# A change to a kernel

A Trainium2 kernel in Tile for eight cores. Each change is traced through the code before it is run; then its result is given, and at the end why.

## The inputs

From the reference program:

~~~python
kernel_name = 'mk_perceiver_d1_seqx_r2_6fbb17'
~~~

The reference program's inputs, by name, type and shape, before any split over the cores:

~~~text
x: bfloat16 [4, 128, 512]
ctx_1024: bfloat16 [4, 2048, 512]
L0_xattn_w_proj: bfloat16 [512, 512]
L0_xattn_b_proj: bfloat16 [512]
L0_attn_norm_w: bfloat16 [512]
L0_attn_W_in: bfloat16 [512, 192]
L0_attn_b_in: bfloat16 [192]
L0_attn_W_x: bfloat16 [64, 64]
L0_attn_b_x: bfloat16 [64]
L0_attn_W_dt: bfloat16 [64, 64]
L0_attn_b_dt: bfloat16 [64]
L0_attn_W_out: bfloat16 [64, 512]
L0_attn_b_out: bfloat16 [512]
L0_ffn_gate_w: bfloat16 [8, 512]
L0_ffn_gate_bias: bfloat16 [8]
L0_ffn_w1: bfloat16 [8, 512, 512]
L0_ffn_w3: bfloat16 [8, 512, 512]
L0_ffn_w2: bfloat16 [8, 512, 512]
L0_ffn_sw1: bfloat16 [1024, 512]
L0_ffn_sw3: bfloat16 [1024, 512]
L0_ffn_sw2: bfloat16 [512, 1024]
~~~

## The kernel

This version passes the check below. Lines that stand in the diff are not repeated here, as marked.

~~~python
import concourse.bass as bass
from concourse import mybir
from concourse.masks import make_identity
BF, F32 = mybir.dt.bfloat16, mybir.dt.float32
AF = mybir.ActivationFunctionType
ALU = mybir.AluOpType
G8 = [list(range(8))]
CB = ("core_a", "core_b")
C8 = ("core_a", "core_b", "hbm")
def input_shard_spec():
    return {
        "x": (CB, None, None),
        "ctx_1024": (CB, None, "hbm"),
        "L0_ffn_w1": (C8, None, None),
        "L0_ffn_w3": (C8, None, None),
        "L0_ffn_w2": (C8, None, None),
        "L0_ffn_sw1": ("hbm", None),
        "L0_ffn_sw3": ("hbm", None),
        "L0_ffn_sw2": (None, "hbm"),
    }
def kernel(tc, ins, outs):
    nc = tc.nc
    x, ctx = ins["x"], ins["ctx_1024"]
    pid = nc.partition_id()
    half = pid % 2
    SC = float(32.0 ** -0.5)
# ... lines 27 to 37 stand in the diff
                                in_=ctx[0, p * 512:(p + 1) * 512, :].rearrange("(c p) d -> p c d", p=128))
        winT = T([128, 1, 512], BF, "winT")
# ... lines 40 to 236 stand in the diff
                        nc.tensor.matmul(ps[:, i, :], lhsT=wT[n][:, c, i * 128:(i + 1) * 128], rhs=x3[:, :, c, :],
                                         start=(c == 0), stop=(c == 3))
            ss = T([128, 4, 128], BF, "ss")
# ... lines 240 to 286 stand in the diff
                                         start=(c == 0), stop=(c == 3))
# ... lines 288 to 318 stand in the diff
~~~

## The check

Each version is built for the chip and then run in the instruction-level simulator with its race detector on. The run must end, and the outputs must be finite and agree with the reference within bounds. A version can fail by a data race, a semaphore race, a deadlock, NaN or inf, wrong values, a read of memory that it has not written, or a refusal by the build. The simulator fills memory that was never written with NaN and refuses most reads of bytes that still belong to an earlier tile. Tile gives a tile its slot at its first write; tiles of one tag take their slots in the order in which the code first writes them, while other ready work may be reordered; a deadlock over slots is found when the kernel is built.

## Change 1, to the kernel above

~~~diff
--- before.py
+++ after.py
@@ -27,11 +27,13 @@
     with tc.sbuf_pool(name="w", bufs=1) as wp, tc.psum_pool(name="psM", bufs=1) as psM:
         def T(shape, dt, name):
             return wp.tile(shape, dt, name=name)
+        ident = T([128, 128], BF, "ident")
+        make_identity(nc, ident[:])
         xt = T([128, 512], BF, "xt")
         nc.scalar.dma_start(out=xt[:], in_=x[0, :, :])
         kT = T([128, 2, 2048], BF, "kT")
-        for p in range(4):
-            nc.sync.dma_start_transpose(out=kT[:, :, p * 512:(p + 1) * 512], in_=ctx[0, p * 512:(p + 1) * 512, :])
+        for a, b in ((0, 512), (512, 1024), (1024, 2048)):
+            nc.sync.dma_start_transpose(out=kT[:, :, a:b], in_=ctx[0, a:b, :])
         vn = T([128, 16, 256], BF, "vn")
         for p in range(4):
             nc.gpsimd.dma_start(out=vn[:, 4 * p:4 * p + 4, :],
@@ -40,197 +42,306 @@
         nc.sync.dma_start_transpose(out=winT[:], in_=ins["L0_attn_W_in"][:, 0:128])
         wpT = T([128, 4, 512], BF, "wpT")
         nc.sync.dma_start_transpose(out=wpT[:], in_=ins["L0_xattn_w_proj"][:, :])
-        names = ("sw1", "sw3", "w1", "w3", "w2", "sw2")
         wT = {}
-        for n in names:
+        for n in ("sw1", "sw3", "w1", "w3", "w2", "sw2"):
             wT[n] = T([128, 4, 512], BF, n + "T")
             src = ins["L0_ffn_" + n]
             src = src[0, :, :] if n[0] == "w" else src[:, :]
             nc.sync.dma_start_transpose(out=wT[n][:], in_=src)
-        wg = T([128, 4, 64], BF, "wg")
-        nc.gpsimd.dma_start(out=wg[:], in_=ins["L0_attn_W_in"][:, 128:192].rearrange("(c p) f -> p c f", p=128))
-        wxd = T([128, 64], BF, "wxd")
-        nc.gpsimd.dma_start(out=wxd[0:64, :], in_=ins["L0_attn_W_x"][:, :])
-        nc.gpsimd.dma_start(out=wxd[64:128, :], in_=ins["L0_attn_W_dt"][:, :])
-        wdt0 = T([64, 64], BF, "wdt0")
-        nc.gpsimd.dma_start(out=wdt0[:], in_=ins["L0_attn_W_dt"][:, :])
-        nw = T([128, 4], BF, "nw")
-        nc.gpsimd.dma_start(out=nw[:], in_=ins["L0_attn_norm_w"][:].rearrange("(c p) -> p c", p=128))
-        binc = T([64, 3], BF, "binc")
-        nc.gpsimd.dma_start(out=binc[:], in_=ins["L0_attn_b_in"][:].rearrange("(c p) -> p c", p=64))
-        bxd = T([64, 2], BF, "bxd")
-        nc.gpsimd.dma_start(out=bxd[:, 0:1], in_=ins["L0_attn_b_x"][:].rearrange("(p c) -> p c", c=1))
-        nc.gpsimd.dma_start(out=bxd[:, 1:2], in_=ins["L0_attn_b_dt"][:].rearrange("(p c) -> p c", c=1))
-        wor = T([64, 512], BF, "wor")
-        nc.gpsimd.dma_start(out=wor[:], in_=ins["L0_attn_W_out"][:, :])
-        woA = T([65, 512], BF, "woA")
-        nc.gpsimd.dma_start(out=woA[64:65, :], in_=ins["L0_attn_b_out"][:].rearrange("(o d) -> o d", o=1))
-        gwn = T([8, 512], BF, "gwn")
-        nc.gpsimd.dma_start(out=gwn[:], in_=ins["L0_ffn_gate_w"][:, :])
-        gbb = T([64, 8], BF, "gbb")
-        nc.gpsimd.dma_start(out=gbb[:], in_=ins["L0_ffn_gate_bias"][:].partition_broadcast(64))
-        bpb = T([128, 512], BF, "bpb")
-        nc.gpsimd.dma_start(out=bpb[:], in_=ins["L0_xattn_b_proj"][:].partition_broadcast(128))
-        idd = T([128, 256], BF, "idd")
-        make_identity(nc, idd[:, 0:128])
-        nc.gpsimd.tensor_copy(idd[:, 128:256], idd[:, 0:128])
-        ident = idd[:, 0:128]
-        perm = T([128, 128], BF, "perm")
-        nc.vector.tensor_copy(perm[:], idd[:, bass.ds(half * 64, 128)])
-        eps5 = T([128, 1], F32, "eps5")
-        nc.vector.memset(eps5[:], 1e-5)
-        ec = T([128, 8], F32, "ec")
-        nc.vector.memset(ec[:], 2.718281828459045)
+        epsP = T([128, 2], F32, "epsP")
+        nc.vector.memset(epsP[:, 0:1], 1e-5)
+        nc.vector.memset(epsP[:, 1:2], 1e-13)
         mh = T([128, 2], F32, "mh")
         nc.vector.memset(mh[:], -0.5)
-        va = T([128, 16, 8, 33], BF, "va")
-        nc.gpsimd.memset(va[:, :, :, 32:33], 1.0)
         qbd = T([128, 2, 4, 128], BF, "qbd")
         nc.vector.memset(qbd[:], 0.0)
-        yT = T([65, 128], BF, "yT")
-        nc.vector.memset(yT[64:65, :], 1.0)
+        va = T([128, 16, 8, 33], BF, "va")
+        nc.vector.memset(va[:, :, :, 32:33], 1.0)
         st = T([128, 6], F32, "st")
         mv = T([128, 2], F32, "mv")
         nc.vector.bn_stats(st[:], xt[:])
         nc.vector.bn_aggr(mv[:], st[:])
-        lnv = T([128, 1], F32, "lnv")
-        nc.scalar.activation(lnv[:], mv[:, 1:2], AF.Ln, bias=eps5[:])
         rs = T([128, 1], F32, "rs")
-        nc.scalar.activation(rs[:], lnv[:], AF.Exp, scale=-0.5)
+        nc.gpsimd.scalar_tensor_tensor(rs[:], epsP[:, 0:1], mv[:, 1:2], mh[:, 0:1], ALU.add, ALU.pow)
         xq = T([128, 256], BF, "xq")
         nc.vector.tensor_scalar(xq[:], xt[:, bass.ds(half * 256, 256)], mv[:, 0:1], rs[:], ALU.subtract, ALU.mult)
         for g in range(2):
-            tq = psM.tile([128, 128], BF, name="tq", tag=("m2" if g else "m"))
-            nc.tensor.transpose(tq[:], xq[:, g * 128:(g + 1) * 128], ident)
+            tq = psM.tile([128, 128], BF, name="tq", tag="b%d" % (1 + g))
+            nc.tensor.transpose(tq[:], xq[:, g * 128:(g + 1) * 128], ident[:])
             for h in range(4):
                 eng = nc.vector.tensor_copy if h % 2 else nc.scalar.copy
                 eng(qbd[32 * h:32 * h + 32, g, h, :], tq[32 * h:32 * h + 32, :])
         for p in range(4):
             nc.vector.tensor_copy(va[:, 4 * p:4 * p + 4, :, 0:32],
                                   vn[:, 4 * p:4 * p + 4, :].rearrange("p c (h d) -> p c h d", h=8))
-        with tc.psum_pool(name="psS", bufs=3) as psS:
-            O = psM.tile([128, 8, 33], F32, name="O", tag="m")
+        gq = nc.gpsimd
+        wg = T([128, 4, 64], BF, "wg")
+        gq.dma_start(out=wg[:], in_=ins["L0_attn_W_in"][:, 128:192].rearrange("(c p) f -> p c f", p=128))
+        wxd = T([128, 64], BF, "wxd")
+        gq.dma_start(out=wxd[0:64, :], in_=ins["L0_attn_W_x"][:, :])
+        gq.dma_start(out=wxd[64:128, :], in_=ins["L0_attn_W_dt"][:, :])
+        nw = T([128, 4], BF, "nw")
+        gq.dma_start(out=nw[:], in_=ins["L0_attn_norm_w"][:].rearrange("(c p) -> p c", p=128))
+        wpn = T([128, 4, 512], BF, "wpn")
+        gq.dma_start(out=wpn[:], in_=ins["L0_xattn_w_proj"][:, :].rearrange("(c p) e -> p c e", p=128))
+        bpb = T([128, 512], BF, "bpb")
+        gq.dma_start(out=bpb[:], in_=ins["L0_xattn_b_proj"][:].partition_broadcast(128))
+        binu = T([128, 1], BF, "binu")
+        gq.dma_start(out=binu[:], in_=ins["L0_attn_b_in"][0:128].rearrange("(p c) -> p c", c=1))
+        brw = T([1, 192], BF, "brw")
+        gq.dma_start(out=brw[:, 0:64], in_=ins["L0_attn_b_x"][:].rearrange("(o d) -> o d", o=1))
+        gq.dma_start(out=brw[:, 64:128], in_=ins["L0_attn_b_dt"][:].rearrange("(o d) -> o d", o=1))
+        gq.dma_start(out=brw[:, 128:192], in_=ins["L0_attn_b_in"][128:192].rearrange("(o d) -> o d", o=1))
+        wor = T([65, 512], BF, "wor")
+        gq.dma_start(out=wor[0:64, :], in_=ins["L0_attn_W_out"][:, :])
+        gq.dma_start(out=wor[64:65, :], in_=ins["L0_attn_b_out"][:].rearrange("(o d) -> o d", o=1))
+        gwn = T([8, 512], BF, "gwn")
+        gq.dma_start(out=gwn[:], in_=ins["L0_ffn_gate_w"][:, :])
+        gbb = T([128, 8], BF, "gbb")
+        gq.dma_start(out=gbb[:], in_=ins["L0_ffn_gate_bias"][:].partition_broadcast(128))
+        def scores(sc, c, stop=True):
+            for g in range(2):
+                nc.tensor.matmul(sc[:, g * 512:(g + 1) * 512], lhsT=kT[:, g, c * 128:(c + 1) * 128],
+                                 rhs=qbd[:, g, :, :].rearrange("p h t -> p (h t)"), start=True, stop=stop)
+        def pv(O, P, c):
+            for h in range(8):
+                nc.tensor.matmul(O[:, h, :], lhsT=P[:, h * 128:(h + 1) * 128], rhs=va[:, c, h, :],
+                                 start=(c == 0 and h == 0), stop=(c == 15), skip_group_check=True)
+        On = T([128, 8, 32], BF, "On")
+        rec = T([128, 8, 1], F32, "rec")
+        def normalise(O):
+            nc.vector.reciprocal(rec[:], O[:, :, 32:33])
+            nc.vector.tensor_tensor(On[:], O[:, :, 0:32], rec[:].to_broadcast([128, 8, 32]), ALU.mult)
+        with tc.psum_pool(name="psS", bufs=2) as psS:
+            O = psM.tile([128, 8, 33], F32, name="O", tag="b0")
             for c in range(16):
                 sc = psS.tile([128, 1024], F32, name="sc")
-                for g in range(2):
-                    nc.tensor.matmul(sc[:, g * 512:(g + 1) * 512], lhsT=kT[:, g, c * 128:(c + 1) * 128],
-                                     rhs=qbd[:, g, :, :].rearrange("p h t -> p (h t)"), start=True, stop=True)
+                scores(sc, c)
                 P = wp.tile([128, 1024], BF, name="P", bufs=3)
                 nc.scalar.activation(P[:], sc[:], AF.Exp, scale=SC)
-                for h in range(8):
-                    nc.tensor.matmul(O[:, h, :], lhsT=P[:, h * 128:(h + 1) * 128], rhs=va[:, c, h, :],
-                                     start=(c == 0 and h == 0), stop=(c == 15), skip_group_check=True)
-            wf = T([128, 4, 3, 64], BF, "wf")
-            for c in range(4):
-                pu = psM.tile([128, 64], F32, name="pu", tag="m2")
-                nc.tensor.matmul(pu[:], lhsT=winT[0:64, 0, c * 128:(c + 1) * 128], rhs=wxd[0:64, :], start=True, stop=True)
-                nc.vector.tensor_scalar(wf[:, c, 0, :], pu[:], nw[:, c:c + 1], None, ALU.mult)
-                pd = psM.tile([128, 64], F32, name="pd", tag="m2")
-                nc.tensor.matmul(pd[:], lhsT=winT[64:128, 0, c * 128:(c + 1) * 128], rhs=wxd[64:128, :], start=True, stop=True)
-                nc.vector.tensor_scalar(wf[:, c, 1, :], pd[:], nw[:, c:c + 1], None, ALU.mult)
-                nc.vector.tensor_scalar(wf[:, c, 2, :], wg[:, c, :], nw[:, c:c + 1], None, ALU.mult)
-            bc = T([64, 3], F32, "bc")
-            pb = psM.tile([64, 2], F32, name="pb", tag="m2")
-            nc.tensor.matmul(pb[:, 0:1], lhsT=wxd[0:64, :], rhs=binc[:, 0:1], start=True, stop=True)
-            nc.tensor.matmul(pb[:, 1:2], lhsT=wdt0[:], rhs=binc[:, 1:2], start=True, stop=True)
-            nc.vector.tensor_tensor(bc[:, 0:2], pb[:], bxd[:], ALU.add)
-            nc.vector.tensor_scalar(bc[:, 1:2], bc[:, 1:2], 0.5, None, ALU.mult)
-            nc.vector.tensor_scalar(bc[:, 2:3], binc[:, 2:3], 0.5, None, ALU.mult)
-            nc.gpsimd.tensor_scalar(woA[0:64, :], wor[:], 0.25, None, ALU.mult)
+                pv(O, P, c)
+            nrm = T([128, 16, 8], F32, "nrm")
+            for p in range(4):
+                sq = wp.tile([128, 1024], BF, name="sq", bufs=2)
+                vv = vn[:, 4 * p:4 * p + 4, :].rearrange("p c d -> p (c d)")
+                nc.vector.tensor_tensor(sq[:], vv, vv, ALU.mult)
+                nc.vector.tensor_reduce(nrm[:, 4 * p:4 * p + 4, :].rearrange("p c h -> p (c h)"),
+                                        sq[:].rearrange("p (g d) -> p g d", d=32), mybir.AxisListType.X, ALU.add)
+            qs = T([128, 256], BF, "qs")
+            nc.vector.tensor_tensor(qs[:], xq[:], xq[:], ALU.mult)
+            qn = T([128, 8], F32, "qn")
+            nc.vector.tensor_reduce(qn[:], qs[:].rearrange("p (g d) -> p g d", d=32), mybir.AxisListType.X, ALU.add)
+            mxs = T([128, 2], BF, "mxs")
+            nc.vector.reduce_max(mxs[:, 0:1], nrm[:].rearrange("p c h -> p (c h)"), axis=mybir.AxisListType.X)
+            nc.vector.reduce_max(mxs[:, 1:2], qn[:], axis=mybir.AxisListType.X)
+            pg = psM.tile([1, 2, 128], F32, name="pg", tag="b3")
+            for j in range(2):
+                nc.tensor.matmul(pg[:, j, :], lhsT=mxs[:, j:j + 1], rhs=ident[:], start=True, stop=True)
+            g2 = T([1, 2], F32, "g2")
+            nc.vector.reduce_max(g2[:], pg[:], axis=mybir.AxisListType.X)
+            gp = T([1, 1], F32, "gp")
+            nc.vector.tensor_tensor(gp[:], g2[:, 0:1], g2[:, 1:2], ALU.mult)
+            flag = T([1, 1], mybir.dt.int32, "flag")
+            nc.vector.tensor_scalar(flag[:], gp[:], float(32 * 75.0 ** 2), None, ALU.is_le)
+            wf = T([128, 4, 192], BF, "wf")
+            for c in range(4):
+                pu = psM.tile([128, 2, 64], F32, name="pu", tag="b3")
+                for j in range(2):
+                    nc.tensor.matmul(pu[:, j, :], lhsT=winT[64 * j:64 * j + 64, 0, c * 128:(c + 1) * 128],
+                                     rhs=wxd[64 * j:64 * j + 64, :], start=True, stop=True)
+                nc.vector.tensor_scalar(wf[:, c, 0:64], pu[:, 0, :], nw[:, c:c + 1], None, ALU.mult)
+                nc.vector.tensor_scalar(wf[:, c, 64:128], pu[:, 1, :], nw[:, c:c + 1], 0.5, ALU.mult, ALU.mult)
+                nc.vector.tensor_scalar(wf[:, c, 128:192], wg[:, c, :], nw[:, c:c + 1], 0.5, ALU.mult, ALU.mult)
+            on5 = T([128, 128], BF, "on5")
+            nc.vector.memset(on5[:], 1.0 / 512)
+            cm = psM.tile([128, 192], F32, name="cm", tag="b3")
+            for c in range(4):
+                nc.tensor.matmul(cm[:], lhsT=on5[:], rhs=wf[:, c, :], start=(c == 0), stop=(c == 3))
+            cms = T([128, 192], F32, "cms")
+            nc.vector.tensor_copy(cms[:], cm[:])
+            wfc = T([128, 4, 193], BF, "wfc")
+            nc.vector.memset(wfc[:, :, 192:193], 1.0 / 512)
+            nc.vector.tensor_tensor(wfc[:, :, 0:192], wf[:], cms[:].unsqueeze(1).to_broadcast([128, 4, 192]), ALU.subtract)
+            M = T([128, 4, 193], BF, "M")
+            for k in range(4):
+                pm = psM.tile([128, 193], F32, name="pm", tag="b3")
+                for c in range(4):
+                    nc.tensor.matmul(pm[:], lhsT=wpn[:, c, k * 128:(k + 1) * 128], rhs=wfc[:, c, :],
+                                     start=(c == 0), stop=(c == 3))
+                nc.vector.tensor_copy(M[:, k, :], pm[:])
+            bro = psM.tile([1, 2, 64], F32, name="bro", tag="b3")
+            for j in range(2):
+                nc.tensor.matmul(bro[:, j, :], lhsT=binu[64 * j:64 * j + 64, :], rhs=wxd[64 * j:64 * j + 64, :], start=True, stop=True)
+            brow = T([1, 192], F32, "brow")
+            nc.vector.tensor_tensor(brow[:, 0:128], bro[:].rearrange("p a b -> p (a b)"), brw[:, 0:128], ALU.add)
+            nc.vector.tensor_copy(brow[:, 128:192], brw[:, 128:192])
+            nc.vector.tensor_scalar(brow[:, 64:192], brow[:, 64:192], 0.5, None, ALU.mult)
+            bhl = T([1, 2, 192], BF, "bhl")
+            nc.vector.tensor_copy(bhl[:, 0, :], brow[:])
+            nc.vector.tensor_tensor(bhl[:, 1, :], brow[:], bhl[:, 0, :], ALU.subtract)
+            one = T([1, 128], BF, "one")
+            nc.vector.memset(one[:], 1.0)
             xb = T([128, 512], F32, "xb")
             nc.gpsimd.tensor_tensor(xb[:], xt[:], bpb[:], ALU.add)
+            xbb = T([128, 512], BF, "xbb")
+            xbm = T([128, 1], F32, "xbm")
+            nc.vector.tensor_copy(xbb[:], xb[:])
+            nc.vector.reduce_sum(xbm[:], xb[:], axis=mybir.AxisListType.X)
+            nc.vector.tensor_scalar(xbm[:], xbm[:], 1.0 / 512, None, ALU.mult)
+            xbc = T([128, 512], BF, "xbc")
+            nc.vector.tensor_scalar(xbc[:], xb[:], xbm[:], None, ALU.subtract)
+            wm = T([128, 4], F32, "wm")
+            nc.vector.reduce_sum(wm[:], wpT[:], axis=mybir.AxisListType.X)
+            nc.vector.tensor_scalar(wm[:], wm[:], 1.0 / 512, None, ALU.mult)
+            wpc = T([128, 4, 512], BF, "wpc")
+            for k in range(4):
+                nc.vector.tensor_scalar(wpc[:, k, :], wpT[:, k, :], wm[:, k:k + 1], None, ALU.subtract)
+            xbT = T([128, 4, 128], BF, "xbT")
+            tx = psM.tile([128, 4, 128], BF, name="tx", tag="b3")
+            for c in range(4):
+                nc.tensor.transpose(tx[:, c, :], xbb[:, c * 128:(c + 1) * 128], ident[:])
+            nc.vector.tensor_copy(xbT[:], tx[:])
+            ppre = psM.tile([128, 193], F32, name="ppre", tag="b2")
+            for c in range(4):
+                nc.tensor.matmul(ppre[:], lhsT=xbT[:, c, :], rhs=wfc[:, c, :], start=(c == 0), stop=False, skip_group_check=True)
+            x1c = psM.tile([128, 512], F32, name="x1c", tag="b1")
+            nc.tensor.matmul(x1c[:], lhsT=ident[:], rhs=xbc[:], start=True, stop=False, skip_group_check=True)
+            wos = T([65, 2], F32, "wos")
+            nc.vector.memset(wos[0:64, 1:2], 0.25)
+            nc.vector.memset(wos[64:65, 1:2], 1.0)
+            nc.vector.reduce_sum(wos[:, 0:1], wor[:], axis=mybir.AxisListType.X)
+            nc.vector.tensor_scalar(wos[:, 0:1], wos[:, 0:1], 1.0 / 512, None, ALU.mult)
+            woc = T([65, 513], BF, "woc")
+            nc.vector.tensor_scalar(woc[:, 0:512], wor[:], wos[:, 0:1], wos[:, 1:2], ALU.subtract, ALU.mult)
+            nc.vector.tensor_scalar(woc[:, 512:513], wos[:, 0:1], wos[:, 1:2], None, ALU.mult)
+            yT = T([65, 128], BF, "yT")
+            nc.vector.memset(yT[64:65, :], 1.0)
             gwT = T([128, 4, 8], BF, "gwT")
-            for c in range(4):
-                pg = psM.tile([128, 8], BF, name="pg", tag="m2")
-                nc.tensor.transpose(pg[:], gwn[:, c * 128:(c + 1) * 128], idd[0:8, 0:8])
-                nc.vector.tensor_copy(gwT[:, c, :], pg[:])
-            rec = T([128, 8, 1], F32, "rec")
-            nc.vector.reciprocal(rec[:], O[:, :, 32:33])
-            On = T([128, 8, 32], BF, "On")
-            nc.vector.tensor_tensor(On[:], O[:, :, 0:32], rec[:].to_broadcast([128, 8, 32]), ALU.mult)
-            tO = psM.tile([128, 2, 128], BF, name="tO", tag="m2")
+            pw = psM.tile([128, 4, 8], BF, name="pw", tag="b3")
+            for c in range(4):
+                nc.tensor.transpose(pw[:, c, :], gwn[:, c * 128:(c + 1) * 128], ident[0:8, 0:8])
+            nc.vector.tensor_copy(gwT[:], pw[:])
+            perm = T([128, 128], BF, "perm")
+            nc.vector.tensor_copy(perm[:, 0:64], ident[:, bass.ds(half * 64, 64)])
+            nc.vector.tensor_copy(perm[:, 64:128], ident[:, bass.ds((pid + 1) % 2 * 64, 64)])
+            pz2 = T([128, 2, 128], BF, "pz2")
+            nc.vector.memset(pz2[:], 0.0)
+            nc.vector.tensor_copy(pz2[:, 0, 0:64], perm[:, 0:64])
+            nc.vector.tensor_copy(pz2[:, 1, 64:128], perm[:, 0:64])
+            ec = T([128, 8], F32, "ec")
+            nc.vector.memset(ec[:], 2.718281828459045)
+            normalise(O)
+            safe = nc.values_load(flag[:], min_val=0, max_val=1)
+            with tc.If(safe == 0, preferred_fallthrough_block=False):
+                mxp = T([128, 8, 4], F32, "mxp")
+                for g in range(2):
+                    for h in range(4):
+                        for kc in range(4):
+                            sn = psS.tile([128, 512], F32, name="sn", tag="sc")
+                            nc.tensor.matmul(sn[:], lhsT=qbd[:, g, h, :], rhs=kT[:, g, kc * 512:(kc + 1) * 512], start=True, stop=True)
+                            nc.vector.reduce_max(mxp[:, 4 * g + h, kc:kc + 1], sn[:], axis=mybir.AxisListType.X)
+                mxb = T([128, 8], BF, "mxb")
+                nc.vector.reduce_max(mxb[:], mxp[:], axis=mybir.AxisListType.X)
+                tm = psM.tile([8, 128], BF, name="tm", tag="b3")
+                nc.tensor.transpose(tm[:], mxb[:], ident[:])
+                mxr = T([8, 8, 128], BF, "mxr")
+                nc.vector.tensor_copy(mxr[:, 0, :], tm[:])
+                for h in range(1, 8):
+                    nc.vector.tensor_copy(mxr[:, h, :], mxr[:, 0, :])
+                nc.vector.tensor_tensor(mxr[:], mxr[:], ident[0:8, 0:8].unsqueeze(2).to_broadcast([8, 8, 128]), ALU.mult)
+                neg = T([8, 128], BF, "neg")
+                nc.vector.memset(neg[:], -1.0)
+                O2 = psM.tile([128, 8, 33], F32, name="O2", tag="b0")
+                for c in range(16):
+                    s2 = psS.tile([128, 1024], F32, name="s2", tag="sc")
+                    scores(s2, c, stop=False)
+                    for g in range(2):
+                        nc.tensor.matmul(s2[:, g * 512:(g + 1) * 512], lhsT=neg[:],
+                                         rhs=mxr[:, 4 * g:4 * g + 4, :].rearrange("p h t -> p (h t)"), start=False, stop=True)
+                    P2 = wp.tile([128, 1024], BF, name="P2", bufs=2)
+                    nc.scalar.activation(P2[:], s2[:], AF.Exp, scale=SC)
+                    pv(O2, P2, c)
+                normalise(O2)
+            tO = psM.tile([128, 2, 128], BF, name="tO", tag="b3")
             for j in range(2):
-                nc.tensor.transpose(tO[:, j, :], On[:, 4 * j:4 * j + 4, :].rearrange("p h d -> p (h d)"), ident)
+                nc.tensor.transpose(tO[:, j, :], On[:, 4 * j:4 * j + 4, :].rearrange("p h d -> p (h d)"), ident[:])
             oT = T([128, 256], BF, "oT")
             nc.vector.tensor_copy(oT[:], tO[:].rearrange("p a b -> p (a b)"))
+        def bcast(dst, src, **kw):
+            with tc.collective(replica_groups=G8, shared_outs=[dst], sems=1) as cc:
+                (r,) = cc.sems
+                n = cc.remote_dma_broadcast_einops(dst, src, remote_sem=r, **kw)
+                cc.wait_inc(r, n, acquire=[dst])
         evO = T([128, 8, 256], BF, "evO")
-        with tc.collective(replica_groups=G8, shared_outs=[evO[:]], sems=1) as cc:
-            (r,) = cc.sems
-            n = cc.remote_dma_broadcast_einops(evO[:], oT[:], remote_sem=r, repeat="R p f -> S p R f")
-            cc.wait_inc(r, n, acquire=[evO[:]])
-        with tc.psum_pool(name="psF", bufs=1) as psF:
-            def stats(src, tag):
-                s = T([128, 6], F32, "st" + tag)
-                m = T([128, 2], F32, "mv" + tag)
-                nc.vector.bn_stats(s[:], src)
-                nc.vector.bn_aggr(m[:], s[:])
-                return m
-            pp = psM.tile([128, 512], F32, name="pp", tag="m")
+        bcast(evO[:], oT[:], repeat="R p f -> S p R f")
+        with tc.psum_pool(name="psF", bufs=2) as psF:
+            def oTk(k):
+                return evO[:, bass.ds((pid // 2) * 2 + k // 2, 1), (k % 2) * 128:(k % 2) * 128 + 128].rearrange("p o t -> p (o t)")
             for k in range(4):
-                nc.tensor.matmul(pp[:], lhsT=evO[:, bass.ds((pid // 2) * 2 + k // 2, 1), (k % 2) * 128:(k % 2) * 128 + 128].rearrange("p o t -> p (o t)"),
-                                 rhs=wpT[:, k, :], start=(k == 0), stop=(k == 3))
-            x1 = T([128, 512], F32, "x1")
-            nc.vector.tensor_tensor(x1[:], pp[:], xb[:], ALU.add)
-            m1 = stats(x1[:], "1")
-            ve = T([128, 2], F32, "ve")
-            nc.vector.tensor_scalar(ve[:, 0:1], m1[:, 1:2], 1e-5, None, ALU.add)
-            nc.vector.tensor_scalar(ve[:, 1:2], m1[:, 1:2], 1.0 + 1e-8, 1e-13, ALU.mult, ALU.add)
+                nc.tensor.matmul(x1c[:], lhsT=oTk(k), rhs=wpc[:, k, :], start=False, stop=(k == 3), skip_group_check=True)
+            for k in range(4):
+                nc.tensor.matmul(ppre[:], lhsT=oTk(k), rhs=M[:, k, :], start=False, stop=(k == 3), skip_group_check=True)
+            RS = float(512.0 ** -0.5)
+            junk = T([128, 512], BF, "junk")
+            v1 = T([128, 1], F32, "v1")
+            nc.scalar.activation(junk[:], x1c[:], AF.Square, scale=RS, accum_out=v1[:])
+            x1b = T([128, 512], BF, "x1b")
+            nc.vector.tensor_copy(x1b[:], x1c[:])
             r1 = T([128, 2], F32, "r1")
-            nc.gpsimd.tensor_tensor(r1[:], ve[:], mh[:], ALU.pow)
-            xn = T([128, 512], BF, "xn")
-            nc.vector.tensor_scalar(xn[:], x1[:], m1[:, 0:1], r1[:, 1:2], ALU.subtract, ALU.mult)
-            sA = T([128, 2], F32, "sA")
-            nc.gpsimd.tensor_scalar(sA[:, 0:1], r1[:, 0:1], 1.0, None, ALU.add)
-            nc.gpsimd.tensor_tensor(sA[:, 1:2], m1[:, 0:1], r1[:, 0:1], ALU.mult)
-            nc.gpsimd.tensor_scalar(sA[:, 1:2], sA[:, 1:2], -1.0, None, ALU.mult)
-            xs = T([128, 512], F32, "xs")
-            nc.scalar.activation(xs[:], x1[:], AF.Identity, bias=sA[:, 1:2], scale=sA[:, 0:1])
-            tn = psM.tile([128, 4, 128], BF, name="tn", tag="m2")
-            for c in range(4):
-                nc.tensor.transpose(tn[:, c, :], xn[:, c * 128:(c + 1) * 128], ident)
-            xnT = T([128, 4, 128], BF, "xnT")
-            nc.vector.tensor_copy(xnT[:, 0:2, :], tn[:, 0:2, :])
-            nc.scalar.copy(xnT[:, 2:4, :], tn[:, 2:4, :])
-            pT = psM.tile([64, 3, 128], F32, name="pT", tag="m")
+            nc.gpsimd.scalar_tensor_tensor(r1[:], epsP[:], v1[:], mh[:], ALU.add, ALU.pow)
+            pps = T([128, 193], BF, "pps")
+            nc.scalar.copy(pps[:], ppre[:])
+            mo = T([128, 1], F32, "mo")
+            nc.scalar.copy(mo[:], ppre[:, 192:193])
+            dr1 = T([128, 128], BF, "dr1")
+            nc.vector.tensor_scalar(dr1[:], ident[:], r1[:, 1:2], None, ALU.mult)
+            drA = T([128, 128], BF, "drA")
+            nc.vector.scalar_tensor_tensor(drA[:], ident[:], r1[:, 0:1], ident[:], ALU.mult, ALU.add)
+            pT = psM.tile([64, 3, 128], F32, name="pT", tag="b3")
             for s in range(3):
-                for c in range(4):
-                    nc.tensor.matmul(pT[:, s, :], lhsT=wf[:, c, s, :], rhs=xnT[:, c, :], start=(c == 0), stop=(c == 3))
+                for j in range(2):
+                    nc.tensor.matmul(pT[:, s, :], lhsT=bhl[:, j, s * 64:(s + 1) * 64], rhs=one[:], start=(s == 0 and j == 0), stop=False,
+                                     skip_group_check=True)
+            for s in range(3):
+                nc.tensor.matmul(pT[:, s, :], lhsT=pps[:, s * 64:(s + 1) * 64], rhs=dr1[:], start=False, stop=True,
+                                 skip_group_check=True)
             Tt = T([64, 3, 128], F32, "Tt")
-            for s in range(3):
-                nc.scalar.activation(Tt[:, s, :], pT[:, s, :], AF.Tanh, bias=bc[:, s:s + 1], scale=1.0 if s == 0 else 0.5)
+            nc.scalar.activation(Tt[:, 0:2, :], pT[:, 0:2, :], AF.Tanh)
+            nc.scalar.activation(Tt[:, 2, :], pT[:, 2, :], AF.Tanh)
+            aa = T([64, 128], F32, "aa")
+            nc.gpsimd.tensor_scalar(aa[:], Tt[:, 1, :], -0.5, 0.5, ALU.mult, ALU.add)
             b2 = T([64, 128], F32, "b2")
             nc.vector.scalar_tensor_tensor(b2[:], Tt[:, 1, :], 1.0, Tt[:, 0, :], ALU.add, ALU.mult)
-            aa = T([64, 128], F32, "aa")
-            nc.vector.tensor_scalar(aa[:], Tt[:, 1, :], -0.5, 0.5, ALU.mult, ALU.add)
             h2 = T([64, 128], F32, "h2")
             nc.vector.tensor_tensor_scan(h2[:], aa[:], b2[:], 0.0, ALU.mult, ALU.add)
             nc.vector.scalar_tensor_tensor(yT[0:64, :], Tt[:, 2, :], 1.0, h2[:], ALU.add, ALU.mult)
-            po = psM.tile([128, 512], F32, name="po", tag="m2")
-            nc.tensor.matmul(po[:], lhsT=yT[:], rhs=woA[:], start=True, stop=True)
-            x2 = T([128, 512], F32, "x2")
-            nc.vector.tensor_tensor(x2[:], po[:], xs[:], ALU.add)
-            x2b = T([128, 512], BF, "x2b")
-            nc.gpsimd.tensor_copy(x2b[:], x2[:])
-            m2 = stats(x2[:], "2")
-            ve2 = T([128, 1], F32, "ve2")
-            nc.vector.tensor_scalar(ve2[:], m2[:, 1:2], 1e-5, None, ALU.add)
+            x2c = psM.tile([128, 512], F32, name="x2c", tag="b0")
+            nc.tensor.matmul(x2c[:], lhsT=drA[:], rhs=x1b[:], start=True, stop=False)
+            nc.tensor.matmul(x2c[:], lhsT=yT[:], rhs=woc[:, 0:512], start=False, stop=True)
+            pmo = psM.tile([128, 1], F32, name="pmo", tag="b2")
+            nc.tensor.matmul(pmo[:], lhsT=yT[:], rhs=woc[:, 512:513], start=True, stop=True)
+            v2 = T([128, 1], F32, "v2")
+            nc.scalar.activation(junk[:], x2c[:], AF.Square, scale=RS, accum_out=v2[:])
+            x2cb = T([128, 512], BF, "x2cb")
+            nc.vector.tensor_copy(x2cb[:], x2c[:])
             r2 = T([128, 1], F32, "r2")
-            nc.gpsimd.tensor_tensor(r2[:], ve2[:], mh[:, 0:1], ALU.pow)
-            x3n = T([128, 512], BF, "x3n")
-            nc.vector.tensor_scalar(x3n[:], x2[:], m2[:, 0:1], r2[:], ALU.subtract, ALU.mult)
-            t3 = psM.tile([128, 4, 128], BF, name="t3", tag="m")
-            for c in range(4):
-                nc.tensor.transpose(t3[:, c, :], x3n[:, c * 128:(c + 1) * 128], perm[:])
+            nc.gpsimd.scalar_tensor_tensor(r2[:], epsP[:, 0:1], v2[:], mh[:, 0:1], ALU.add, ALU.pow)
+            dr2 = T([128, 128], BF, "dr2")
+            nc.vector.tensor_scalar(dr2[:], perm[:], r2[:], None, ALU.mult)
+            t3 = psM.tile([128, 4, 128], F32, name="t3", tag="b1")
+            for c in range(4):
+                nc.tensor.matmul(t3[:, c, :], lhsT=x2cb[:, c * 128:(c + 1) * 128], rhs=dr2[:], start=True, stop=True)
             x3 = T([128, 2, 4, 64], BF, "x3")
             nc.vector.tensor_copy(x3[:, 0, :, :], t3[:, :, 0:64])
             nc.scalar.copy(x3[:, 1, :, :], t3[:, :, 64:128])
+            mo2 = T([128, 1], F32, "mo2")
+            nc.vector.tensor_tensor(mo2[:], pmo[:], mo[:], ALU.add)
+            x2b = T([128, 512], BF, "x2b")
+            nc.scalar.activation(x2b[:], x2c[:], AF.Identity, bias=mo2[:])
             ev3 = T([128, 8, 256], BF, "ev3")
-            with tc.collective(replica_groups=G8, shared_outs=[ev3[:]], sems=1) as cc:
-                (r,) = cc.sems
-                n = cc.remote_dma_broadcast_einops(ev3[:], x3[:, 0, :, :].rearrange("p c t -> p (c t)"), remote_sem=r, repeat="R p f -> S p R f")
-                cc.wait_inc(r, n, acquire=[ev3[:]])
-            s1 = psF.tile([128, 4, 128], F32, name="s1", tag="a", bufs=2)
-            s3 = psF.tile([128, 4, 128], F32, name="s3", tag="b", bufs=2)
+            bcast(ev3[:], x3[:, 0, :, :].rearrange("p c t -> p (c t)"), repeat="R p f -> S p R f")
+            s1 = psF.tile([128, 4, 128], F32, name="s1", tag="a")
+            s3 = psF.tile([128, 4, 128], F32, name="s3", tag="b")
             for ps, n in ((s1, "sw1"), (s3, "sw3")):
                 for i in range(4):
                     for c in range(4):
@@ -240,47 +351,48 @@
             nc.scalar.activation(ss[:], s1[:], AF.Silu)
             hs = T([128, 4, 128], BF, "hs")
             nc.vector.tensor_tensor(hs[:], s3[:], ss[:], ALU.mult)
-            pz = psF.tile([128, 512], F32, name="pz", tag="y", bufs=2)
+            pz = psM.tile([128, 512], F32, name="pz", tag="b2")
             for i in range(4):
                 nc.tensor.matmul(pz[:], lhsT=hs[:, i, :], rhs=wT["sw2"][:, i, :], start=(i == 0), stop=(i == 3))
-            zo = T([64, 512], BF, "zo")
-            zp = T([64, 512], BF, "zp")
-            nc.scalar.copy(zo[:], pz[0:64, :])
-            nc.vector.tensor_copy(zp[:], pz[64:128, :])
-            evZ = T([64, 8, 512], BF, "evZ")
-            with tc.collective(replica_groups=G8, shared_outs=[evZ[:]], sems=1) as cc:
-                (r,) = cc.sems
-                n = cc.remote_dma_broadcast_einops(evZ[:], zp[:], remote_sem=r, repeat="R p f -> S p R f")
-                cc.wait_inc(r, n, acquire=[evZ[:]])
-            pl = psM.tile([64, 8], F32, name="pl", tag="m2")
-            for c in range(4):
-                nc.tensor.matmul(pl[:], lhsT=x3[:, 0, c, :], rhs=gwT[:, c, :], start=(c == 0), stop=(c == 3))
-            mx = T([64, 1], F32, "mx")
+            zo = T([128, 256], BF, "zo")
+            zp = T([128, 256], BF, "zp")
+            for z, o in ((zp, 64), (zo, 0)):
+                nc.scalar.copy(z[0:64, :], pz[o:o + 64, 0:256])
+                nc.vector.tensor_copy(z[64:128, :], pz[o:o + 64, 256:512])
+            evZ = T([128, 8, 256], BF, "evZ")
+            bcast(evZ[:], zp[:], repeat="R p f -> S p R f")
+            pl = psM.tile([128, 8], F32, name="pl", tag="b3")
+            xd = T([128, 4, 2, 64], BF, "xd")
+            for j in range(2):
+                nc.gpsimd.tensor_copy(xd[:, :, j, :], x3[:, 0, :, :])
+            for c in range(4):
+                nc.tensor.matmul(pl[:], lhsT=xd[:, c, :, :].rearrange("p a b -> p (a b)"), rhs=gwT[:, c, :], start=(c == 0), stop=(c == 3))
+            mx = T([128, 1], F32, "mx")
             nc.vector.reduce_max(mx[:], pl[:], axis=mybir.AxisListType.X)
-            lg = T([64, 8], F32, "lg")
+            lg = T([128, 8], F32, "lg")
             nc.vector.tensor_scalar(lg[:], pl[:], mx[:], None, ALU.subtract)
-            eg = T([64, 8], F32, "eg")
-            nc.gpsimd.tensor_tensor(eg[:], ec[0:64, :], lg[:], ALU.pow)
-            sg = T([64, 1], F32, "sg")
+            eg = T([128, 8], F32, "eg")
+            nc.gpsimd.tensor_tensor(eg[:], ec[:], lg[:], ALU.pow)
+            sg = T([128, 1], F32, "sg")
             nc.vector.reduce_sum(sg[:], eg[:], axis=mybir.AxisListType.X)
-            rg = T([64, 1], F32, "rg")
+            rg = T([128, 1], F32, "rg")
             nc.vector.reciprocal(rg[:], sg[:])
-            sco = T([64, 8], F32, "sco")
+            sco = T([128, 8], F32, "sco")
             nc.vector.tensor_scalar(sco[:], eg[:], rg[:], None, ALU.mult)
-            sb = T([64, 8], F32, "sb")
+            sb = T([128, 8], F32, "sb")
             nc.vector.tensor_tensor(sb[:], sco[:], gbb[:], ALU.add)
-            top = T([64, 8], F32, "top")
+            top = T([128, 8], F32, "top")
             nc.vector.max(top[:], sb[:])
-            gt = T([64, 8], F32, "gt")
+            gt = T([128, 8], F32, "gt")
             nc.vector.scalar_tensor_tensor(gt[:], sb[:], top[:, 1:2], sco[:], ALU.is_ge, ALU.mult)
-            dg = T([64, 8, 64], BF, "dg")
-            nc.vector.tensor_tensor(dg[:], idd[0:64, 0:64].unsqueeze(1).to_broadcast([64, 8, 64]),
-                                    gt[:].unsqueeze(2).to_broadcast([64, 8, 64]), ALU.mult)
+            dg = T([128, 8, 128], BF, "dg")
+            for r in range(8):
+                nc.vector.tensor_scalar(dg[:, r, :], ident[:], gt[:, r:r + 1], None, ALU.mult)
             hT = T([128, 4, 512], BF, "hT")
             e3 = ev3[:].rearrange("p r (c t) -> p r c t", c=4)
             for i in range(4):
-                h1 = psF.tile([128, 512], F32, name="h1", tag="a", bufs=2)
-                h3 = psF.tile([128, 512], F32, name="h3", tag="b", bufs=2)
+                h1 = psF.tile([128, 512], F32, name="h1", tag="a")
+                h3 = psF.tile([128, 512], F32, name="h3", tag="b")
                 for ps, n in ((h1, "w1"), (h3, "w3")):
                     for c in range(4):
                         nc.tensor.matmul(ps[:], lhsT=wT[n][:, c, i * 128:(i + 1) * 128], rhs=e3[:, :, c, :],
@@ -288,31 +400,28 @@
                 sl = wp.tile([128, 512], BF, name="sl", bufs=2)
                 nc.scalar.activation(sl[:], h1[:], AF.Silu)
                 nc.vector.tensor_tensor(hT[:, i, :], h3[:], sl[:], ALU.mult)
-            ysb = T([64, 8, 512], BF, "ysb")
+            pf = psM.tile([128, 256], F32, name="pf", tag="b0")
+            nc.tensor.matmul(pf[:], lhsT=pz2[:, 0, :], rhs=x2b[:, 0:256], start=True, stop=False)
+            nc.tensor.matmul(pf[:], lhsT=pz2[:, 1, :], rhs=x2b[:, 256:512], start=False, stop=False)
+            nc.tensor.matmul(pf[:], lhsT=ident[:], rhs=zo[:], start=False, stop=False)
+            nc.tensor.matmul(pf[:], lhsT=ident[:],
+                             rhs=evZ[:, bass.ds((pid // 2) * 2 + (pid + 1) % 2, 1), :].rearrange("p o d -> p (o d)"), start=False, stop=False)
+            ysb = T([128, 8, 256], BF, "ysb")
             for k in range(4):
-                py = psF.tile([128, 512], F32, name="py", tag="y", bufs=2)
+                py = psM.tile([128, 512], F32, name="py", tag="b%d" % (1 + k % 2))
                 for i in range(4):
                     nc.tensor.matmul(py[:], lhsT=hT[:, i, k * 128:(k + 1) * 128], rhs=wT["w2"][:, i, :], start=(i == 0), stop=(i == 3))
-                nc.scalar.copy(ysb[:, 2 * k, :], py[0:64, :])
-                nc.vector.tensor_copy(ysb[:, 2 * k + 1, :], py[64:128, :])
-            yr = T([64, 8, 512], BF, "yr")
-            with tc.collective(replica_groups=G8, shared_outs=[yr[:]], sems=1) as cc:
-                (r,) = cc.sems
-                n = cc.remote_dma_broadcast_einops(yr[:], ysb[:], remote_sem=r, rearrange="R p S f -> S p R f")
-                cc.wait_inc(r, n, acquire=[yr[:]])
-            pf = psM.tile([64, 512], F32, name="pf", tag="m")
-            nc.tensor.matmul(pf[:], lhsT=perm[:, 0:64], rhs=x2b[:], start=True, stop=False)
-            nc.tensor.matmul(pf[:], lhsT=idd[0:64, 0:64], rhs=zo[:], start=False, stop=False)
-            nc.tensor.matmul(pf[:], lhsT=idd[0:64, 0:64],
-                             rhs=evZ[:, bass.ds((pid // 2) * 2 + (pid + 1) % 2, 1), :].rearrange("p o d -> p (o d)"), start=False, stop=False)
+                for j in range(2):
+                    nc.scalar.copy(ysb[0:64, 2 * k + j, :], py[64 * j:64 * j + 64, 0:256])
+                    nc.vector.tensor_copy(ysb[64:128, 2 * k + j, :], py[64 * j:64 * j + 64, 256:512])
+            yr = T([128, 8, 256], BF, "yr")
+            bcast(yr[:], ysb[:], rearrange="R p S f -> S p R f")
             for k in range(8):
                 nc.tensor.matmul(pf[:], lhsT=dg[:, k, :], rhs=yr[:, k, :], start=False, stop=(k == 7))
-            ob = T([64, 512], BF, "ob")
-            nc.vector.tensor_copy(ob[:, 0:256], pf[:, 0:256])
-            nc.scalar.copy(ob[:, 256:512], pf[:, 256:512])
-            evF = T([64, 8, 512], BF, "evF")
-            with tc.collective(replica_groups=G8, shared_outs=[evF[:]], sems=1) as cc:
-                (r,) = cc.sems
-                n = cc.remote_dma_broadcast_einops(evF[:], ob[:], remote_sem=r, repeat="R p f -> S p R f")
-                cc.wait_inc(r, n, acquire=[evF[:]])
-            nc.sync.dma_start(out=outs[0][:, :, :].flatten().rearrange("(r p d) -> p r d", r=8, p=64), in_=evF[:])
+            ob = T([128, 256], BF, "ob")
+            nc.vector.tensor_copy(ob[:], pf[:])
+            evF = T([128, 8, 256], BF, "evF")
+            bcast(evF[:], ob[:], repeat="R p f -> S p R f")
+            ov = outs[0][:, :, :].rearrange("b (h t) (e d) -> e t (b h) d", h=2, e=2)
+            for e in range(2):
+                nc.sync.dma_start(out=ov[e], in_=evF[64 * e:64 * e + 64, :, :])
~~~

### Trace

1. Hunks, in order.
- Hunk 1: `ident` built first; kT loaded by three transposes (512, 512, 1024 rows).
- Hunk 2, setup and attention: small loads moved; `epsP`; psM tags become b0 to b3; psS bufs 3 to 2.
- Hunk 2, new work: an `If` fallback, folded weights (`wfc`, `M`, `wpc`, `woc`), x1 kept centred in PSUM (`x1c`) beside its projection (`ppre`), diagonal scaling, helper `bcast`.
- Hunk 3: gate and outputs go from 64 to 128 partitions (`zo`, `zp`, `evZ`, `xd`, `dg`).
- Hunk 4: `pf` starts before the exchange, on tag b0; `py` on b1/b2; the output is stored in two DMAs.

2. PSUM space. psM has four tags with bufs=1, so four banks. `sc` is [128,1024] F32 = 4096 B = 2 banks, and bufs=2 gives four. The sum is 8. psF later has tags a and b with bufs=2, so four banks, again 8. It fits.

3. Slot order.
- b0: O, O2, x2c, pf. `normalise(O)` stands before the If, and `x2b` reads x2c before pf.
- b1: tq, x1c, t3, py0, py2. The last x1c reads are `junk` and `x1b`, both before t3.
- b2: tq, ppre, pmo, pz, py1, py3. `mo2` reads pmo before pz is written.
- b3: pg, pu four times, cm, pm four times, bro, tx, pw, (tm), tO, pT, pl. Each is read before the next first write.

No cycle over slots appears.

4. Kept-open groups. ppre starts at c==0 and ends with `M[:, 3, :]`; x1c starts with `ident` and ends with `wpc[:, 3, :]`. They lie in different banks, so one start does not clear the other. In pT only s=0, j=0 starts. The Trainium skill's PSUM page says that this clears the bits over the whole bank, so s=1, j=0 and s=2, j=0 overwrite and j=1 adds. The bits work out.

5. Are x1 and the norm still the same values? x1c is x + b + attention projection minus the row mean, because `xbc` and `wpc` are centred. `accum_out=v1` sums (x1c·512^-0.5)², which is the variance. `r1` = (epsP + v1)^-0.5 for both eps. ppre column 192 is the mean, through `wfc[:, :, 192:193]` = 1/512. x2c = x1c(1+r) + centred `woc` output, and `mo2` restores the mean. The factors 0.5 in `wf` and `brow` match the old `scale=0.5` and halved biases. The algebra closes; the additional bf16 roundings (`x1b`, `pps`) are a small risk.

6. The If. `gp` is max|v|²·max|q|². The threshold 32·75² = 180000 bounds SC·|q||k| by 75, and exp(75) is finite in F32 and bf16. With g=0, h=0, kc=0, `sn` is [128,512], one bank. s2 gets scores with stop=False and then -max through K=8. `normalise(O)` writes `On` before the branch, so the untaken path leaves `On` written. The If closes on `normalise(O2)`.

7. The pu loop, c=0. The lines are `pu = psM.tile([128, 2, 64], F32, name="pu", tag="b3")`, then for j: `nc.tensor.matmul(pu[:, j, :], lhsT=winT[64 * j:64 * j + 64, 0, ...], rhs=wxd[64 * j:64 * j + 64, :], start=True, stop=True)`. pu is 512 B in one bank. At j=0 the operands start at partition 0 with K=64: array rows 0 to 63. At j=1 they start at partition 64: rows 64 to 127. Both write all 128 partitions of that bank, at columns 0-63 and 64-127.

Does anything order them? The TensorE page says that the row tile follows the operand's start partition and that matmuls in distinct row groups run concurrently. The PSUM page says that different row tiles may not access one bank at the same time, that software must keep them apart, and that disjoint columns do not help (error 1004 measured). Tile gives two TensorE instructions queue order only, which does not suffice across row tiles.

Before the change, `pu` and `pd` were separate tiles of tag m2 with bufs=1. The write of pd had to wait for the VectorE read of pu. That wait is gone with the merge: both matmuls now precede the first `wf` write. This repeats for c = 0, 1, 2, 3.

8. bro has the same form: `lhsT=binu[64 * j:64 * j + 64, :], rhs=wxd[64 * j:64 * j + 64, :]` into `bro[:, j, :]`, [1,2,64] F32, one bank, quadrant 0. Before, both pb matmuls used operands at partition 0 (`wdt0` was loaded there for it), so one row tile. Now there are two row tiles back to back with no wait.

9. Other mixed K in one bank: pT has K=1 and then K=128, s2 has K=128 and then K=8, x2c K=128 and then K=65. These share array rows 0-31, so they are not disjoint row tiles of one mode. pg uses K=128 for both j. Only pu and bro form the pair.

10. Exchange and output. evZ partition 64e+t holds column half e; `zp` takes pz rows 64-127, the partner's tokens, since `perm[:, 64:128]` is the other half. `pz2[:, 0, :]` sends x2b columns 0-255 to partitions 0-63, `pz2[:, 1, :]` columns 256-511 to 64-127. `dg` needs gates on both halves, and `xd` duplicates the tokens to supply them. In `ov` the b stride 65536 is twice the h stride 32768, so (b h) merges to r=8; ov[e] is [64,8,256], equal to the evF slice. It closes.

11. Operand rules. GpSimd takes only SBUF operands (`epsP`, `mv`, `v1`, `Tt`, `x3`). Sums go to F32; the bf16 reductions (`mxs`, `mxb`) are maxima. Memsets of `wos` and `yT` start at partitions 0 and 64. SBUF total is about 150 KiB, well under the limit. Whether GpSimd accepts `scalar_tensor_tensor` the Trainium skill does not say.

12. Weighing. Slots, values and layout close. What stays open is step 7, met first, and step 8: two unsynchronised TensorE writes from row tiles 0 and 64 into one bank. If the detector counts that pair, the version fails as a PSUM bank conflict; otherwise it is expected to pass. The forecast is the conflict at `pu`, with rounding a distant second.

Verdict before the run: it fails with a data race (chance of passing: 39 in 100).

### Result

The version was refused by the build.

~~~text
ValueError: I-153: Engine Pool is invalid for TensorScalarPtr instruction. Must be DVE. A scalar_tensor_tensor runs only on the Vector engine (DVE), and the compiler refuses the program. Use nc.vector.scalar_tensor_tensor
~~~

## Trying a fix

I-153 says that a scalar_tensor_tensor runs only on the Vector engine, while this one was given to Pool. The change issues it from `nc.gpsimd` at three places: for `rs` from `mv[:, 1:2]`, for `r1` from `v1[:]` and for `r2` from `v2[:]`. Each fuses `ALU.add` of `epsP` with `ALU.pow` by `mh`. The `rs` line comes first in the code, but the message names no line. The build refuses the program before anything is run. Step 11 left this acceptance open. The repair has to keep add followed by pow without that instruction on Pool. Merely moving it would put `ALU.pow` on the Vector engine, which no passing line does. The version before added on `nc.vector` and raised with `nc.gpsimd.tensor_tensor`, so all three places take that form.

~~~diff
--- before.py
+++ after.py
@@ -63,5 +63,7 @@
         nc.vector.bn_aggr(mv[:], st[:])
         rs = T([128, 1], F32, "rs")
-        nc.gpsimd.scalar_tensor_tensor(rs[:], epsP[:, 0:1], mv[:, 1:2], mh[:, 0:1], ALU.add, ALU.pow)
+        ve0 = T([128, 1], F32, "ve0")
+        nc.vector.tensor_tensor(ve0[:], epsP[:, 0:1], mv[:, 1:2], ALU.add)
+        nc.gpsimd.tensor_tensor(rs[:], ve0[:], mh[:, 0:1], ALU.pow)
         xq = T([128, 256], BF, "xq")
         nc.vector.tensor_scalar(xq[:], xt[:, bass.ds(half * 256, 256)], mv[:, 0:1], rs[:], ALU.subtract, ALU.mult)
@@ -289,5 +291,7 @@
             nc.vector.tensor_copy(x1b[:], x1c[:])
             r1 = T([128, 2], F32, "r1")
-            nc.gpsimd.scalar_tensor_tensor(r1[:], epsP[:], v1[:], mh[:], ALU.add, ALU.pow)
+            ve1 = T([128, 2], F32, "ve1")
+            nc.vector.tensor_scalar(ve1[:], epsP[:], v1[:], None, ALU.add)
+            nc.gpsimd.tensor_tensor(r1[:], ve1[:], mh[:], ALU.pow)
             pps = T([128, 193], BF, "pps")
             nc.scalar.copy(pps[:], ppre[:])
@@ -326,5 +330,7 @@
             nc.vector.tensor_copy(x2cb[:], x2c[:])
             r2 = T([128, 1], F32, "r2")
-            nc.gpsimd.scalar_tensor_tensor(r2[:], epsP[:, 0:1], v2[:], mh[:, 0:1], ALU.add, ALU.pow)
+            ve2 = T([128, 1], F32, "ve2")
+            nc.vector.tensor_tensor(ve2[:], epsP[:, 0:1], v2[:], ALU.add)
+            nc.gpsimd.tensor_tensor(r2[:], ve2[:], mh[:, 0:1], ALU.pow)
             dr2 = T([128, 128], BF, "dr2")
             nc.vector.tensor_scalar(dr2[:], perm[:], r2[:], None, ALU.mult)
~~~

No scalar_tensor_tensor is left on Pool, and the power uses the Pool form that passed before. Three small F32 tiles add 16 bytes of data per partition before padding, and Tile orders each add before its power. The refusal hid everything that follows it: the row tiles of `pu` and `bro` in one bank, the open groups, the `If` and the bf16 roundings have not been run. Those weigh more than the patch, with the `pu` pair first. Chance of passing: 60 in 100.

The patched version failed with a data race.

~~~text
concourse.bass_interp.WorkerRaceCondition: Worker process crashed during simulation: 1 (exit code 1), 2 (exit code 1), 3 (exit code 1), 4 (exit code 1), 5 (exit code 1), 6 (exit code 1), 7 (exit code 1), 8 (exit code 1)
Worker 1 raised bass_rust.PsumBankConflict: PSUM bank conflict (core 0): PE WRITE(pu_442) and the earlier PE WRITE(pu_442) both use PSUM bank 3, partitions 0-31, and nothing orders them: the earlier instruction is PE instruction #138 and engine PE is only synchronized with PE instructions through #116. PSUM collision: two Tensor Engine matmuls from different row tiles (stationary operands at SBUF partitions 0 and 64, tiling mode 64x128) write the same PSUM bank quadrant (partitions 0-127 and 0-127) without ordering. The PE array runs different row tiles of one tiling mode concurrently; on trn2 [cut]
[cut]
~~~

### A second try, on top of the first

The first fault is gone: the build accepts the patched powers, and a fault that the refusal hid now shows. It is the one that step 7 found. Both PE writes named are to `pu_442`, in bank 3. For j=0 and j=1, `winT[64 * j:64 * j + 64, ...]` gives stationary operands at SBUF partitions 0 and 64, tiling mode 64x128, with no read between the writes. The earlier write is PE instruction #138, and PE is only synchronized through #116. The end of the message is cut. Merging `pu` and `pd` removed the VectorE read that parted them. `bro` in step 8 repeats the slip. Each half needs its own tile of tag b3, read before the next is written; queue order or disjoint columns do not suffice.

~~~diff
--- before.py
+++ after.py
@@ -148,10 +148,10 @@
             wf = T([128, 4, 192], BF, "wf")
             for c in range(4):
-                pu = psM.tile([128, 2, 64], F32, name="pu", tag="b3")
-                for j in range(2):
-                    nc.tensor.matmul(pu[:, j, :], lhsT=winT[64 * j:64 * j + 64, 0, c * 128:(c + 1) * 128],
-                                     rhs=wxd[64 * j:64 * j + 64, :], start=True, stop=True)
-                nc.vector.tensor_scalar(wf[:, c, 0:64], pu[:, 0, :], nw[:, c:c + 1], None, ALU.mult)
-                nc.vector.tensor_scalar(wf[:, c, 64:128], pu[:, 1, :], nw[:, c:c + 1], 0.5, ALU.mult, ALU.mult)
+                pu = psM.tile([128, 64], F32, name="pu", tag="b3")
+                nc.tensor.matmul(pu[:], lhsT=winT[0:64, 0, c * 128:(c + 1) * 128], rhs=wxd[0:64, :], start=True, stop=True)
+                nc.vector.tensor_scalar(wf[:, c, 0:64], pu[:], nw[:, c:c + 1], None, ALU.mult)
+                pd = psM.tile([128, 64], F32, name="pd", tag="b3")
+                nc.tensor.matmul(pd[:], lhsT=winT[64:128, 0, c * 128:(c + 1) * 128], rhs=wxd[64:128, :], start=True, stop=True)
+                nc.vector.tensor_scalar(wf[:, c, 64:128], pd[:], nw[:, c:c + 1], 0.5, ALU.mult, ALU.mult)
                 nc.vector.tensor_scalar(wf[:, c, 128:192], wg[:, c, :], nw[:, c:c + 1], 0.5, ALU.mult, ALU.mult)
             on5 = T([128, 128], BF, "on5")
@@ -172,9 +172,9 @@
                                      start=(c == 0), stop=(c == 3))
                 nc.vector.tensor_copy(M[:, k, :], pm[:])
-            bro = psM.tile([1, 2, 64], F32, name="bro", tag="b3")
+            brow = T([1, 192], F32, "brow")
             for j in range(2):
-                nc.tensor.matmul(bro[:, j, :], lhsT=binu[64 * j:64 * j + 64, :], rhs=wxd[64 * j:64 * j + 64, :], start=True, stop=True)
-            brow = T([1, 192], F32, "brow")
-            nc.vector.tensor_tensor(brow[:, 0:128], bro[:].rearrange("p a b -> p (a b)"), brw[:, 0:128], ALU.add)
+                bro = psM.tile([1, 64], F32, name="bro", tag="b3")
+                nc.tensor.matmul(bro[:], lhsT=binu[64 * j:64 * j + 64, :], rhs=wxd[64 * j:64 * j + 64, :], start=True, stop=True)
+                nc.vector.tensor_tensor(brow[:, 64 * j:64 * j + 64], bro[:], brw[:, 64 * j:64 * j + 64], ALU.add)
             nc.vector.tensor_copy(brow[:, 128:192], brw[:, 128:192])
             nc.vector.tensor_scalar(brow[:, 64:192], brow[:, 64:192], 0.5, None, ALU.mult)
~~~

With one slot of tag b3, the write at partition 64 waits for the VectorE read of the write at partition 0, and the next c waits in the same way. Tag b3 still holds one bank, and each tile is read before the next is written, so no slot cycle arises. The values are the same. What comes after this point, the `If`, the open groups and the bf16 roundings, may not have been reached yet and carries the remaining risk. Chance of passing: 75 in 100.

The patched version passed the check.

The run confirms that the build accepts the split powers and that the check passes with separate tiles in the `pu` and `bro` pairs; the patched version was not run on a chip. The patch cures both faults. It gives up the fused calls and the shared tile of each pair. `bro` was never reported or tested alone. In the first try, "The version before added on `nc.vector`" holds for `r1` and `r2` only: `rs` came from `AF.Ln` and `AF.Exp`. In the second try, "Each half needs its own tile of tag b3" is stricter than the rule: two tiles in different banks would also keep the row tiles apart.

## Why change 1 failed

The build decides the first fault: a `scalar_tensor_tensor` belongs to the Vector engine and is refused on Pool, and any one of the three calls is enough. The rule comes from the message. Before the change the printed calls of that kind were all on `nc.vector`, and `rs` needed no power at all, so nothing put the rule to the test.

The second fault follows the PSUM page's rule that different row tiles may not write one bank at the same time. Separate single-slot tiles, each read before the next was written, had protected `pu` and `pd`; operands at partition 0 alone had protected the bias pair.

On a chip. The build refuses this version, so no program exists and nothing reaches a chip.

The trace in hindsight. Step 11 raised the deciding question, whether GpSimd accepts `scalar_tensor_tensor`, and left it open. Step 12 then left it out of the weighing. The printed code gave a warning: the version before the change kept its printed `scalar_tensor_tensor` calls on `nc.vector` and gave Pool simpler forms. That made the three calls an untried pair of instruction and engine, though it did not prove a refusal.

Step 12's list of what stays open was false, because it omitted that question, and so was its "otherwise it is expected to pass": a build refusal comes before any simulated access. The verdict named a data race, which this version never reached.

Steps 7 and 9 hold. The first try's run reported the pair at `pu` once the refusal was gone, as step 12 forecast. Step 8 applies the same rule to `bro`, which no run reported. The patched version separates both pairs and passes.

To carry over. When a change fuses two operations into one `scalar_tensor_tensor`, check that the call stays on the Vector engine; if its legality on Pool is unsettled, a build refusal should be weighed ahead of any race.
